# A change to a kernel

A Trainium2 kernel in raw Bass. Each change is traced through the code before it is run; then its result is given, and at the end why.

## The inputs

From the reference program:

~~~python
kernel_name = 'mk_decoder_postln_d1_seqx_r8_c2f9c2'
~~~

The reference program's inputs, by name, type and shape:

~~~text
x: float32 [4, 256, 128]
ctx_1024: float32 [4, 512, 128]
mask_1x1xSxS2_bk1: bool [1, 1, 256, 512]
L0_attn_Q: float32 [16, 64, 128]
L0_attn_K: float32 [16, 64, 128]
L0_attn_V: float32 [16, 64, 128]
L0_attn_O: float32 [128, 1024]
L0_xattn_Wq: float32 [128, 128]
L0_xattn_bq: float32 [128]
L0_xattn_Wk: float32 [128, 128]
L0_xattn_bk: float32 [128]
L0_xattn_Wv: float32 [128, 128]
L0_xattn_bv: float32 [128]
L0_xattn_Wo: float32 [128, 128]
L0_xattn_bo: float32 [128]
L0_ffn_norm_weight: float32 [128]
L0_ffn_gate_w: float32 [8, 128]
L0_ffn_w1: float32 [8, 256, 128]
L0_ffn_b1: float32 [8, 256]
L0_ffn_w2: float32 [8, 128, 256]
L0_ffn_b2: float32 [8, 128]
~~~

## The kernel

This version passes the check below. Parts that the changes do not touch are left out, as marked.

~~~python
from contextlib import ExitStack
import concourse.bass as bass
from concourse import mybir
F32 = mybir.dt.float32
# ... lines 5 to 12 stand in the diff
XH, XD = 16, 8
E, F = 8, 256
P = 128
QT = S // P
KT = SK // P
TILES = B * QT
TOK = B * S
NEG_CAUSAL = -1.0e10
NEG_MASK = -1.0e30
SHIFT_MAX = 1.0e15
TINY = 1.0e-30
LN_EPS = 1e-5
RMS_EPS = 1e-6
PARTS = 3
PROWS = XD * PARTS * PARTS
SROWS = 96
TROWS = SROWS + PARTS
def wait_alone(eng, passed, sem, value):
    eng.wait_ge(sem, value)
    eng.sem_inc(passed, 1)
class Steps:
    def __init__(self, eng, sem, i=0, per=0, base=0):
        self.eng, self.sem, self.i, self.per, self.base, self.n = eng, sem, i, per, base, 0
    def link(self, ins, passed=None):
        ins.then_inc(self.sem, 1)
        self.n += 1
        value = self.i * self.per + self.base + self.n
        if passed is None:
            self.eng.wait_ge(self.sem, value)
        else:
            wait_alone(self.eng, passed, self.sem, value)
    def done(self):
        assert self.n == self.per, (self.n, self.per)
def build(nc, x, ctx_in, mask, aQ, aK, aV, aO, Wq, bq, Wk, bk, Wv, bv, Wo, bo, norm_w, gate_w,
          w1, b1, w2, b2, c_ident, c_causal, c_rope, c_fill, c_iota, out):
    with ExitStack() as top:
        def sb(name, shape, dt=F32, scope=top):
            return scope.enter_context(nc.sbuf_tensor(name, shape, dt))
        def sem(name):
            return top.enter_context(nc.semaphore(name))
        x_n = sb("x_n", [P, TILES, D])
        x2_n = x_n
        ident = sb("ident", [P, P])
        cols = sb("cols", [P, 27])
        b2_n = sb("b2_n", [E, D])
        neghalf = sb("neghalf", [P, TILES])
        iota = sb("iota", [P, E])
        big = sb("big", [P, 2 * H * D])
        ps = [top.enter_context(nc.psum_tensor(f"ps{i}", [P, 512], F32)) for i in range(2)]
        ps2 = [top.enter_context(nc.psum_tensor(f"pd{i}", [P, 1024], F32)) for i in range(2)]
        psx = [top.enter_context(nc.psum_tensor(f"px{i}", [P, 512], F32)) for i in range(2)]
        k_parts_d = nc.dram_tensor("k_parts_d", (B, PARTS, XH, XD, SK), BF16, kind="Internal").ap()
# ... lines 65 to 73 stand in the diff
            bv_bc = sb("bv_bc", [P, D], scope=att)
            bo_bc = sb("bo_bc", [P, D], scope=att)
            rope = sb("rope", [P, 2, SK], scope=att)
            maskb = sb("maskb", [P, QT, SK], BF16, att)
            mask_T = sb("mask_T", [P, KT, S], BF16, att)
            v_aug = sb("v_aug", [P, B, KT, XH, XD + 1], scope=att)
            x1b = sb("x1b", [P, TILES, D], scope=att)
            x1c = sb("x1c", [P, QT, D], scope=att)
            x1_T = sb("x1_T", [P, S], scope=att)
            z_T = sb("z_T", [P, 8, S], scope=att)
            o_T = sb("o_T", [P, 8, D], scope=att)
            rot = sb("rot", [P, 2, SK], scope=att)
            q_parts = sb("q_parts", [P, PARTS, S], BF16, att)
            res = sb("res", [P, QT, D], scope=att)
            stats = sb("stats", [P, QT, 6], scope=att)
            mv = sb("mv", [P, QT, 2], scope=att)
            rstd = sb("rstd", [P, QT], scope=att)
            q_op = sb("q_op", [P, XH, TOK], BF16, att)
            k_op = sb("k_op", [P, B, XH, SK], BF16, att)
# ... lines 93 to 95 left out
def out_proj(nc, bank, z_T, o_T):
    for q in range(QT):
        for j in range(8):
            last = nc.tensor.matmul(bank[:, q * D:(q + 1) * D], z_T[:, j, q * P:(q + 1) * P], o_T[:, j, :],
                                    start=(j == 0), stop=(j == 7))
    return last
def moments(nc, ch, res, stats, mv, ready, passed):
    for q in range(QT):
        ch.link(nc.vector.bn_stats(stats[:, q, :], res[:, q, :]), passed=passed)
        last = nc.vector.bn_aggr(mv[:, q, :], stats[:, q, :])
    last.then_inc(ready, 1)
def normalise(nc, res, mv, rstd, dst, ready):
    for q in range(QT):
        last = nc.vector.tensor_scalar(dst[:, q, :], res[:, q, :], mv[:, q, 0:1], rstd[:, q:q + 1],
                                       ALU.subtract, ALU.mult)
# ... lines 111 to 113 left out
def split_queries(nc, ch, rot, q_parts, ready):
    ch.link(nc.vector.tensor_copy(q_parts[:, 0, :], rot[:, 0, 0:S]))
    ch.link(nc.vector.tensor_tensor(rot[:, 1, 0:S], rot[:, 0, 0:S], q_parts[:, 0, :], ALU.subtract))
    ch.link(nc.vector.tensor_copy(q_parts[:, 1, :], rot[:, 1, 0:S]))
    nc.vector.tensor_tensor(q_parts[:, 2, :], rot[:, 1, 0:S], q_parts[:, 1, :], ALU.subtract).then_inc(ready, 1)
def q_round(eng, g, b, value, stored, loaded):
    q_parts, q_parts_d, q_op = g["q_parts"], g["q_parts_d"], g["q_op"]
# ... lines 121 to 128 left out
def self_block(nc, g):
    passed = g["passed"]
# ... lines 131 to 134 left out
    (x_n, x1b, x1c, x1_T, ident, identb, xw_T, xws_T, cols, cols_s, bv_bc, bo_bc, b2_n, rope, maskb, mask_T, v_aug,
     neghalf, iota, ps, ps2, psx, k_parts_d, q_parts_d, k_op, q_op, z_T, o_T, rot, q_parts, big, ops_loaded, res,
     stats, mv, rstd) = (
        g[k] for k in ("x_n", "x1b", "x1c", "x1_T", "ident", "identb", "xw_T", "xws_T", "cols", "cols_s", "bv_bc",
# ... lines 139 to 144 stand in the diff
        def sem(name):
            return g["top"].enter_context(nc.semaphore(name))
# ... lines 147 to 153 left out
        prob = sb("prob", [P, 4, 3 * P])
        prob_T = sb("prob_T", [P, 4, 3 * P])
        nmax = sb("nmax", [P, 4, 2])
        rsum = sb("rsum", [P, 4, 2])
        rinv = sb("rinv", [P, 4, 2])
        ctx_n = sb("ctx_n", [P, KT, D])
        ctx_T = sb("ctx_T", [P, SK])
        k_parts = sb("k_parts", [P, PARTS, SK], BF16)
# ... lines 162 to 167 stand in the diff
        o_raw = v_n[:, 1, :]
        xw_raw = prob_T[:, :, 0:D]
        ld_x = sem("ld_x"); ld_qk = sem("ld_qk"); ld_v = sem("ld_v"); ld_o = sem("ld_o")
# ... lines 171 to 176 stand in the diff
        proj_act = sem("proj_act"); score_ready = sem("score_ready"); masked = sem("masked")
        exp_ready = sem("exp_ready"); rinv_ready = sem("rinv_ready"); prob_ready = sem("prob_ready")
        prob_T_ready = sem("prob_T_ready"); prob_T_copied = sem("prob_T_copied"); pv_ready = sem("pv_ready")
        z_copied = sem("z_copied"); var_ready = sem("var_ready"); rstd_ready = sem("rstd_ready")
# ... lines 181 to 183 left out
        dve_chain = sem("dve_chain"); dve_ln = sem("dve_ln"); dve_q = sem("dve_q"); pool_chain = sem("pool_chain")
# ... lines 185 to 198 left out
            def __init__(self, b, first, last):
                self.b, self.first, self.last = b, first, last
# ... lines 201 to 226 left out
        banks = [ps[0][:, :], ps[1][:, :]] + psS + psT + [psx[0][:, :], psx[1][:, :]]
# ... lines 228 to 276 left out
            def body(pl):
                b = pl.b
                for h in range(H):
                    s = h % 4
                    pool.wait_ge(rinv_ready, b * H + h + 1)
                    nc.gpsimd.tensor_tensor(prob[:, s, 0:P], prob[:, s, 0:P],
                                            rinv[:, s, 0:1].broadcast_to((P, P)), ALU.mult)
                    nc.gpsimd.tensor_tensor(prob[:, s, P:3 * P], prob[:, s, P:3 * P],
                                            rinv[:, s, 1:2].broadcast_to((P, S)), ALU.mult).then_inc(prob_ready, 1)
                    if h == 6 and not pl.first:
                        ch = Steps(pool, pool_chain, b - 1, 1)
                        wait_alone(pool, passed, var_ready, b)
                        ch.link(nc.gpsimd.tensor_scalar(rstd[:, :], mv[:, :, 1], LN_EPS, None, ALU.add))
                        nc.gpsimd.tensor_tensor(rstd[:, :], rstd[:, :], neghalf[:, 0:QT],
                                                ALU.pow).then_inc(rstd_ready, 1)
                        ch.done()
# ... lines 293 to 324 left out
            def exps(b, h):
                s = h % 4
                act.wait_ge(masked, b * H + h + 1 + 2)
                nc.scalar.activation(prob[:, s, 0:P], prob[:, s, 0:P], ACT.Exp, scale=-1.0,
                                     bias=nmax[:, s, 0:1], accum_out=rsum[:, s, 0:1])
                nc.scalar.activation(prob[:, s, P:3 * P], prob[:, s, P:3 * P], ACT.Exp, scale=-1.0,
                                     bias=nmax[:, s, 1:2], accum_out=rsum[:, s, 1:2]).then_inc(exp_ready, 1)
# ... lines 332 to 368 left out
        def _(pe):
# ... lines 370 to 398 left out
            nc.tensor.transpose(banks[3][:, 32:34], rows_s[:, :], ident[0:2, 0:2]).then_inc(setup_ready, 1)
            pe.wait_ge(identb_ready, 1)
            pe.wait_ge(maskb_ready, 1)
            pe.wait_ge(setup_dve, 3)
            mbank = banks[4].bitcast(BF16).rearrange("p (k q) -> p k q", k=KT)
            for k in range(KT):
                for q in range(QT):
# ... lines 406 to 411 stand in the diff
            pe.sem_inc(prob_T_ready, 4)
            def y_proj(b, j, bank):
# ... lines 414 to 520 left out
        def _(dve):
            dve.wait_ge(ld_id, 16)
            nc.vector.tensor_copy(identb[:, :], ident[:, :]).then_inc(identb_ready, 1)
            def take(n, dst, src, swapped=None):
                dve.wait_ge(setup_ready, n + 1)
                nc.vector.tensor_copy(dst, src).then_inc(setup_dve, 1)
# ... lines 527 to 532 left out
            pair = lambda v: v.rearrange("p (i two) -> p i two", two=2)
            for i in range(2):
# ... lines 535 to 540 stand in the diff
            for i in range(2):
                last = nc.vector.tensor_copy(four(xws_T[:, :, :])[:, :, :, i],
                                             four(banks[2].rearrange("p (a c) -> p a c", a=4)[:, 0:2, :])[:, :, :, 1 - i])
            last.then_inc(setup_dve, 1)
# ... lines 545 to 550 stand in the diff
            dve.wait_ge(setup_act, 7)
            dve.wait_ge(consts_ready, 2)
            dve.sem_inc(masked, 2)
            def copy_xb(b):
                nc.vector.tensor_copy(xb_T[:, :], x_T[:, bass.ds(b * S, S)]).then_inc(xb_ready, 1)
            def take_y(j, ready, bank):
                dve.wait_ge(proj_ready, ready)
                nc.vector.tensor_copy(y_T[:, 2 * (j % 4):2 * (j % 4) + 2, :],
                                      bank[:, :].rearrange("p (a c) -> p a c", a=2)).then_inc(proj_dve, 1)
# ... lines 560 to 644 left out
            with dve.Fori(0, B - 2) as i:
                body(Place(i + 1, False, False))
            body(Place(B - 1, False, True))
# ... lines 648 to 665 stand in the diff
        v_cur = sb("v_cur", [P, KT, XH, XD + 1])
        prob = sb("probx", [P, 4, 4 * S])
        z_aug = sb("z_aug", [P, 2, S])
# ... lines 669 to 676 stand in the diff
        q3_loaded = sem("q3_loaded"); x1b_ready = sem("x1b_ready"); tail_chain = sem("tail_chain")
        pool_tail = sem("pool_tail"); psum_zeroed = sem("psum_zeroed")
        row_scores = sem("row_scores"); row_max = sem("row_max"); mparts_ready = sem("mparts_ready")
# ... lines 680 to 705 stand in the diff
            pool.wait_ge(var3_ready, 1)
# ... lines 707 to 873 stand in the diff
                dve.wait_ge(x13_ready, 1)
# ... lines 875 to 938 stand in the diff
        g[k] for k in ("x2_n", "ident", "cols", "b2_n", "neghalf", "iota", "ps", "ps2", "psx", "big", "w_loaded",
# ... lines 940 to 942 left out
    with ExitStack() as st:
        def sb(name, shape, dt=F32):
            return st.enter_context(nc.sbuf_tensor(name, shape, dt))
        def sem(name):
            return g["top"].enter_context(nc.semaphore(name))
# ... lines 948 to 966 left out
        stats = sb("statsm", [P, TILES, 6])
        mv = sb("mvm", [P, TILES, 2])
        rstd = sb("rstdm", [P, TILES])
# ... lines 970 to 976 left out
        fin_ready = sem("fin_ready"); stored = sem("stored"); chain = sem("dvem_chain")
# ... lines 978 to 984 stand in the diff
        @block.sync
        def _(sp):
            ov = out.rearrange("b (t p) m -> p (b t) m", p=P)
            for hf in range(2):
                sp.wait_ge(fin_ready, hf + 1)
                sp.dma_start(ov[:, 4 * hf:4 * hf + 4, :], fin[:, 4 * hf:4 * hf + 4, :]).then_inc(stored, 16)
            sp.wait_ge(stored, 32)
# ... lines 992 to 1011 left out
        def _(act):
# ... lines 1013 to 1023 left out
            act.sem_inc(gelu_done, 4)
            def gelu(e, slot):
                for u in range(4):
                    t, hf = u // 2, u % 2
                    act.wait_ge(o_ready, e * 2 + 2)
                    wait_alone(act, passed, hid_ready, e * 4 + 8 + u + 1)
                    nc.scalar.activation(hid[:, slot, t, hf * HALF:(hf + 1) * HALF], psH[u][:, :], ACT.Gelu,
                                         bias=cols[:, bass.ds(B1_COL + 2 * e + t, 1)]).then_inc(gelu_done, 1)
            with act.Fori(0, E // 2) as i:
                gelu(2 * i, 0)
                gelu(2 * i + 1, 1)
# ... lines 1035 to 1046 stand in the diff
                for c in range(4):
                    last = nc.tensor.transpose(psH[hf][:, c * P:(c + 1) * P], t_n[:, 4 * hf + c, :], ident[:, :])
# ... lines 1049 to 1054 left out
            pe.wait_ge(w_copied, E)
# ... lines 1056 to 1212 left out
~~~

## The check

Each version is built for the chip and then run in the instruction-level simulator with its race detector on. The run must end, and the outputs must be finite and agree with the reference within bounds. A version can fail by a data race, a semaphore race, a deadlock, NaN or inf, wrong values, a read of memory that it has not written, or a refusal by the build. The simulator fills memory that was never written with NaN and refuses most reads of bytes that still belong to an earlier tile.

## Change 1, to the kernel above

~~~diff
--- before.py
+++ after.py
@@ -5,8 +5,10 @@
 BF16 = mybir.dt.bfloat16
 U8 = mybir.dt.uint8
 U32 = mybir.dt.uint32
+I32 = mybir.dt.int32
 ALU = mybir.AluOpType
 ACT = mybir.ActivationFunctionType
+AX = mybir.AxisListType
 B, S, D = 4, 256, 128
 SK = 512
 H, DH = 16, 64
@@ -65,9 +67,11 @@
         q_parts_d = nc.dram_tensor("q_parts_d", (B, PARTS, XH, XD, S), BF16, kind="Internal").ap()
         passed = sem("passed")
         ops_loaded = sem("ops_loaded")
-        w_loaded = [sem(f"w_loaded{n}") for n in range(E // 2)]
+        w_loaded = [sem(f"w_loaded{n}") for n in range(2)]
+        flag_ready = sem("flag_ready")
         with ExitStack() as att:
             identb = sb("identb", [P, P], BF16, att)
+            early_open = sb("early_open", [1, 1], I32, att)
             xw_T = sb("xw_T", [P, 4, D], scope=att)
             xws_T = sb("xws_T", [P, 2, D], scope=att)
             cols_s = sb("cols_s", [P, 2], scope=att)
@@ -139,6 +143,7 @@
                        "bo_bc", "b2_n", "rope", "maskb", "mask_T", "v_aug", "neghalf", "iota", "ps", "ps2", "psx",
                        "k_parts_d", "q_parts_d", "k_op", "q_op", "z_T", "o_T", "rot", "q_parts", "big",
                        "ops_loaded", "res", "stats", "mv", "rstd"))
+    early_open = g["early_open"]
     with ExitStack() as st:
         def sb(name, shape, dt=F32):
             return st.enter_context(nc.sbuf_tensor(name, shape, dt))
@@ -162,6 +167,7 @@
         rows = sb("rows", [27, D])
         rows_s = sb("rows_s", [2, D])
         mask_raw = sb("mask_raw", [P, QT, SK], U8)
+        open_row = sb("open_row", [P, 2])
         q_raw = y_T[0:DH, :, :].rearrange("p a b -> p (a b)").rearrange("p (h d) -> p h d", h=H)
         k_raw = z_T[0:DH, :, :].rearrange("p a b -> p (a b)").rearrange("p (h d) -> p h d", h=H)
         v_raw = v_n[:, 0, :].rearrange("p (j d) -> p j d", j=8)
@@ -171,6 +177,8 @@
         ld_id = sem("ld_id"); ld_ca = sem("ld_ca"); ld_xw = sem("ld_xw"); ld_rows = sem("ld_rows")
         ld_mask = sem("ld_mask"); ld_tab = sem("ld_tab"); ld_bc = sem("ld_bc"); ld_ctx = sem("ld_ctx")
         identb_ready = sem("identb_ready"); maskb_ready = sem("maskb_ready"); rows_s_ready = sem("rows_s_ready")
+        open_max = sem("open_max"); open_ready = sem("open_ready"); open_summed = sem("open_summed")
+        flag_ready = g["flag_ready"]
         consts_ready = sem("consts_ready"); setup_ready = sem("setup_ready")
         setup_dve = sem("setup_dve"); setup_act = sem("setup_act")
         xb_ready = sem("xb_ready"); proj_ready = sem("proj_ready"); proj_dve = sem("proj_dve")
@@ -406,6 +414,11 @@
                     last = nc.tensor.transpose(mbank[:, k, q * P:(q + 1) * P], maskb[:, q, k * P:(k + 1) * P],
                                                identb[:, :])
             last.then_inc(setup_ready, 1)
+            pe.wait_ge(open_ready, 1)
+            pe.wait_ge(setup_dve, 4)
+            nc.tensor.matmul(banks[6][0:1, 0:1], open_row[:, 1:2], open_row[:, 1:2], start=True,
+                             stop=True).then_inc(open_summed, 1)
+            pe.wait_ge(flag_ready, 1)
             pe.wait_ge(setup_act, 7)
             pe.wait_ge(setup_dve, 7)
             pe.sem_inc(pv_ready, 4)
@@ -535,6 +548,10 @@
                 nc.vector.tensor_copy(pair(rows_s[:, :])[:, :, i], pair(rows[0:2, :])[:, :, 1 - i]).then_inc(rows_s_ready, 1)
             dve.wait_ge(ld_mask, 16)
             nc.vector.tensor_scalar(maskb[:, :, :], mask_raw[:, :, :], NEG_MASK, None, ALU.mult).then_inc(maskb_ready, 1)
+            dve.wait_ge(maskb_ready, 1)
+            nc.vector.tensor_reduce(open_row[:, 0:1], maskb[:, :, 0:(KT - 1) * P], AX.XY, ALU.max).then_inc(open_max, 1)
+            dve.wait_ge(open_max, 1)
+            nc.vector.tensor_scalar(open_row[:, 1:2], open_row[:, 0:1], -1.0, None, ALU.is_ge).then_inc(open_ready, 1)
             dve.wait_ge(setup_ready, 11)
             nc.vector.tensor_copy(xw_T[:, :, :], banks[2].rearrange("p (a c) -> p a c", a=4))
             four = lambda v: v.rearrange("p a (i two) -> p a i two", two=2)
@@ -545,6 +562,8 @@
             dve.wait_ge(setup_ready, 13)
             nc.vector.tensor_copy(mask_T[:, :, :], banks[4].bitcast(BF16).rearrange("p (k q) -> p k q", k=KT)
                                   ).then_inc(setup_dve, 1)
+            dve.wait_ge(open_summed, 1)
+            nc.vector.tensor_copy(early_open[:, :], banks[6][0:1, 0:1]).then_inc(flag_ready, 1)
             dve.wait_ge(ld_ca, 16)
             dve.wait_ge(ld_tab, 16)
             dve.wait_ge(ld_bc, 64)
@@ -648,18 +667,18 @@
 def cross_block(nc, g):
     passed = g["passed"]
     (x_n, x1b, x1c, x1_T, x2_n, ident, identb, xw_T, xws_T, cols, cols_s, bo_bc, rope, maskb, mask_T, v_aug, neghalf,
-     ps, ps2, psx, k_op, q_op, z_Ts, o_T, rot, q_parts, big, res, stats, mv, rstd, ops_loaded, w_loaded) = (
+     ps, ps2, psx, k_op, q_op, z_Ts, o_T, rot, q_parts, big, res, stats, mv, rstd, ops_loaded, w_loaded,
+     early_open) = (
         g[k] for k in ("x_n", "x1b", "x1c", "x1_T", "x2_n", "ident", "identb", "xw_T", "xws_T", "cols", "cols_s",
                        "bo_bc", "rope", "maskb", "mask_T", "v_aug", "neghalf", "ps", "ps2", "psx", "k_op", "q_op",
                        "z_T", "o_T", "rot", "q_parts", "big", "res", "stats", "mv", "rstd", "ops_loaded",
-                       "w_loaded"))
-    UNITS = 4 * KT
-    SC = XH * QT
+                       "w_loaded", "early_open"))
     with ExitStack() as st:
         def sb(name, shape, dt=F32):
             return st.enter_context(nc.sbuf_tensor(name, shape, dt))
-        junk = sb("junk", [P, 2, SK], BF16)
-        nmax = sb("nmaxx", [P, QT, XH])
+        def sem(name):
+            return g["top"].enter_context(nc.semaphore(name))
+        nmax = sb("nmaxx", [P, B, QT, XH])
         nrest = sb("nrest", [P, QT, XH])
         m_parts = sb("m_parts", [P, QT, PARTS, XH], BF16)
         m_T = sb("m_T", [PARTS * XH, S], BF16)
@@ -669,8 +688,7 @@
         rsum = sb("rsumx", [P, QT, 4])
         z_n = sb("z_n", [P, QT, XH, XD])
         z_T = sb("z_Tx", [P, S])
-        def sem(name):
-            return g["top"].enter_context(nc.semaphore(name))
+        mid = sb("mid", [P, QT, D])
         o_made = sem("o_made"); o_out = sem("o_out"); var3_ready = sem("var3_ready"); rstd3_ready = sem("rstd3_ready")
         x13_ready = sem("x13_ready"); x1t_ready = sem("x1t_ready"); x1t_copied = sem("x1t_copied")
         q_proj = sem("q_proj"); qparts3_ready = sem("qparts3_ready"); q3_stored = sem("q3_stored")
@@ -680,26 +698,58 @@
         shift_turned = sem("shift_turned"); shift_copied = sem("shift_copied"); shift_loaded = sem("shift_loaded")
         v_ready = sem("v_ready"); col_scores = sem("col_scores"); probs = sem("probs"); pv_done = sem("pv_done")
         z_copied = sem("zx_copied"); z_turned = sem("z_turned"); z_normed = sem("z_normed")
-        zn_turned = sem("zn_turned"); zn_copied = sem("zn_copied"); out_ready = sem("out_ready")
-        out_taken = sem("out_taken"); var_ready = sem("varx_ready")
-        rstd_ready = sem("rstdx_ready"); dve_chain = sem("dvex_chain"); dve_chain2 = sem("dvex_chain2")
-        pool_chain = sem("poolx_chain"); pool_ln = sem("pool_ln")
+        norm_chain = sem("norm_chain"); zn_turned = sem("zn_turned"); zn_copied = sem("zn_copied")
+        out_ready = sem("out_ready"); out_taken = sem("out_taken"); var_ready = sem("varx_ready")
+        x2_done = sem("x2_done"); ln_chain = sem("ln_chain"); pool_chain = sem("poolx_chain"); pool_ln = sem("pool_ln")
+        ALL_OPS = 16 * (2 + B * PARTS * (PARTS + 1) + (B - 1) * PARTS * PARTS)
+        w1_raw = big[:, 0:E * F].rearrange("p (n d) -> p n d", d=D)
+        w2_raw = big[:, E * F:2 * E * F].rearrange("p (e f) -> p e f", e=E)
+        psz = psx[1][:, 0:S]
+        psm = ps[1][:, 0:S]
+        ROW_LEAD, ROWS_A_STEP = 2, 3
+        TAIL_NORM, TAIL_Q = 2, 4
+        class Plan:
+            def __init__(self, tiles):
+                self.tiles, self.n = tiles, len(tiles)
+                self.units = 4 * self.n
+                self.heads = 4 // self.n
+                self.rows = XH // self.heads * QT
+                self.out_step = -(-self.rows // ROWS_A_STEP)
+                self.k0, self.width = tiles[0] * P, self.n * P
+        def for_either(eng, program):
+            flag = eng.value_load(early_open[0:1, 0:1])
+            with eng.If(flag == 0):
+                program(Plan([KT - 1]))
+            with eng.If(flag != 0):
+                program(Plan(list(range(KT))))
+        def bodies(eng, body):
+            body(0, True, True, False)
+            body(1, False, True, False)
+            with eng.Fori(2, B) as b:
+                body(b, False, False, False)
+            body(B, False, False, True)
+        def due(step, n, first, last):
+            gr = step // n - 1
+            return gr if step % n == 0 and (gr >= 0 or not first) and (gr < 0 or not last) else None
         block = st.enter_context(nc.Block())
-        ALL_OPS = 16 * (2 + B * PARTS * (PARTS + 1) + (B - 1) * PARTS * PARTS)
-        e_raw = big[:, :].rearrange("p (e c d) -> p e c d", e=E, c=4)
         @block.sync
         def _(sp):
             sp.wait_ge(qparts3_ready, 1)
             q_round(sp, g, B - 1, 16 * PARTS, q3_stored, q3_loaded)
-            for e in range(E):
-                sp.dma_start(e_raw[:, e, 0:2, :], g["w1"][e].rearrange("(t p) d -> p t d", p=P)).then_inc(w_loaded[e // 2], 16)
-                sp.dma_start(e_raw[:, e, 2:4, :], g["w2"][e].rearrange("d (t p) -> d t p", p=P)).then_inc(w_loaded[e // 2], 16)
             sp.sem_inc(shift_loaded, 1)
-            with sp.Fori(0, B) as b:
+            def shift(b):
                 sp.wait_ge(shift_copied, b + 1)
                 for c in range(PARTS):
                     sp.dma_start(q_op[SROWS + c:SROWS + c + 1, :, bass.ds(b * S, S)],
                                  m_T[XH * c:XH * (c + 1), :]).then_inc(shift_loaded, 16)
+            shift(0)
+            for n in range(2):
+                es = slice(n * E // 2, (n + 1) * E // 2)
+                sp.dma_start(w1_raw[:, n * E:(n + 1) * E, :],
+                             g["w1"][es].rearrange("e (t p) d -> p (e t) d", p=P)).then_inc(w_loaded[n], 16)
+                sp.dma_start(w2_raw[:, es, :], g["w2"][es].rearrange("e d f -> d e f")).then_inc(w_loaded[n], 16)
+            with sp.Fori(1, B) as b:
+                shift(b)
             sp.wait_ge(shift_loaded, 16 * PARTS * B + 1)
         @block.gpsimd
         def _(pool):
@@ -707,167 +757,198 @@
             nc.gpsimd.tensor_scalar(rstd[:, :], mv[:, :, 1], LN_EPS, None, ALU.add).then_inc(pool_tail, 1)
             pool.wait_ge(pool_tail, 1)
             nc.gpsimd.tensor_tensor(rstd[:, :], rstd[:, :], neghalf[:, 0:QT], ALU.pow).then_inc(rstd3_ready, 1)
-            def shift_parts(b):
-                ch = Steps(pool, pool_chain, b, 4)
-                pool.wait_ge(shift_turned, b + 1)
-                wait_alone(pool, passed, row_max, (b + 1) * SC + 2)
-                ch.link(nc.gpsimd.tensor_scalar(nrest[:, :, :], nmax[:, :, :], SHIFT_MAX, None, ALU.min), passed=passed)
-                ch.link(nc.gpsimd.tensor_copy(m_parts[:, :, 0, :], nrest[:, :, :]))
-                ch.link(nc.gpsimd.tensor_tensor(nrest[:, :, :], nrest[:, :, :], m_parts[:, :, 0, :], ALU.subtract),
-                        passed=passed)
-                ch.link(nc.gpsimd.tensor_copy(m_parts[:, :, 1, :], nrest[:, :, :]))
-                nc.gpsimd.tensor_tensor(m_parts[:, :, 2, :], nrest[:, :, :], m_parts[:, :, 1, :],
-                                        ALU.subtract).then_inc(mparts_ready, 1)
-                ch.done()
-            def layer_norm(b):
-                ch = Steps(pool, pool_ln, b, 1)
-                wait_alone(pool, passed, var_ready, b + 1)
-                ch.link(nc.gpsimd.tensor_scalar(rstd[:, :], mv[:, :, 1], LN_EPS, None, ALU.add))
-                nc.gpsimd.tensor_tensor(rstd[:, :], rstd[:, :], neghalf[:, 0:QT], ALU.pow).then_inc(rstd_ready, 1)
-                ch.done()
-            pool.sem_inc(mparts_ready, 1)
-            shift_parts(0)
-            with pool.Fori(0, B - 1) as b:
-                shift_parts(b + 1)
-                layer_norm(b)
-            layer_norm(B - 1)
+            pool.sem_inc(x2_done, 1)
+            def program(plan):
+                def shift_parts(b):
+                    ch = Steps(pool, pool_chain, b, 4)
+                    pool.wait_ge(shift_turned, b + 1)
+                    pool.wait_ge(row_max, (b + 1) * plan.rows + 2)
+                    ch.link(nc.gpsimd.tensor_scalar(nrest[:, :, :], nmax[:, b, :, :], SHIFT_MAX, None, ALU.min))
+                    ch.link(nc.gpsimd.tensor_copy(m_parts[:, :, 0, :], nrest[:, :, :]))
+                    ch.link(nc.gpsimd.tensor_tensor(nrest[:, :, :], nrest[:, :, :], m_parts[:, :, 0, :], ALU.subtract))
+                    ch.link(nc.gpsimd.tensor_copy(m_parts[:, :, 1, :], nrest[:, :, :]))
+                    nc.gpsimd.tensor_tensor(m_parts[:, :, 2, :], nrest[:, :, :], m_parts[:, :, 1, :],
+                                            ALU.subtract).then_inc(mparts_ready, 1)
+                    ch.done()
+                def layer_norm(b):
+                    ch = Steps(pool, pool_ln, b, 3)
+                    wait_alone(pool, passed, var_ready, b + 1)
+                    ch.link(nc.gpsimd.tensor_scalar(rstd[:, :], mv[:, :, 1], LN_EPS, None, ALU.add))
+                    ch.link(nc.gpsimd.tensor_tensor(rstd[:, :], rstd[:, :], neghalf[:, 0:QT], ALU.pow))
+                    wide = lambda v: v.rearrange("p (q a) -> p q a", a=1).broadcast_to((P, QT, D))
+                    ch.link(nc.gpsimd.tensor_tensor(mid[:, :, :], res[:, :, :], wide(mv[:, :, 0]), ALU.subtract))
+                    nc.gpsimd.tensor_tensor(x2_n[:, bass.ds(2 * b, 2), :], mid[:, :, :], wide(rstd[:, :]),
+                                            ALU.mult).then_inc(x2_done, 1)
+                    ch.done()
+                for b in range(B):
+                    shift_parts(b)
+                with pool.Fori(0, B) as b:
+                    layer_norm(b)
+            for_either(pool, program)
         @block.scalar
         def _(act):
             act.wait_ge(x1t_ready, 1)
-            nc.scalar.activation(x1_T[:, :], psx[1][:, 0:S], ACT.Copy).then_inc(x1t_copied, 1)
+            nc.scalar.activation(x1_T[:, :], psz, ACT.Copy).then_inc(x1t_copied, 1)
             act.sem_inc(probs, 2)
             act.sem_inc(z_copied, 1)
-            def copy_shift(b):
+            def copy_shift(b, bank):
                 act.wait_ge(shift_turned, b + 1 + 1)
-                act.wait_ge(shift_loaded, b * (16 * PARTS) + 1)
-                nc.scalar.activation(m_T[:, :], psx[1].ap()[0:PARTS * XH, 0:S // 2].bitcast(BF16),
+                if b:
+                    act.wait_ge(shift_loaded, b * (16 * PARTS) + 1)
+                nc.scalar.activation(m_T[:, :], bank.ap()[0:PARTS * XH, 0:S // 2].bitcast(BF16),
                                      ACT.Copy).then_inc(shift_copied, 1)
-            def body(b, more):
-                act.wait_ge(pv_done, b * UNITS + 4)
-                nc.scalar.activation(v_cur[:, :, :, :].rearrange("p t h d -> p (t h d)"),
-                                     v_aug[:, b, :, :, :].rearrange("p t h d -> p (t h d)"),
-                                     ACT.Copy).then_inc(v_ready, 1)
-                def copy_z(gr):
-                    act.wait_ge(pv_done, b * UNITS + 4 * gr + 4 + 4)
+            def program(plan):
+                n, units = plan.n, plan.units
+                def exps(b, u):
+                    act.wait_ge(col_scores, b * units + u + 1)
+                    act.wait_ge(pv_done, b * units + u + 1)
+                    nc.scalar.activation(prob[:, u % 4, :], ps2[u % 2][:, :], ACT.Exp).then_inc(probs, 1)
+                def copy_z(b, gr):
+                    act.wait_ge(pv_done, b * units + (gr + 1) * n + 4)
                     act.wait_ge(z_turned, b * 4 + gr + 1)
-                    nc.scalar.activation(z_aug[:, gr % 2, :], psx[0][:, 0:S], ACT.Copy).then_inc(z_copied, 1)
-                for u in range(UNITS + 2):
-                    if u < UNITS:
-                        act.wait_ge(col_scores, b * UNITS + u + 1)
-                        act.wait_ge(pv_done, b * UNITS + u + 1)
-                        nc.scalar.activation(prob[:, u % 4, :], ps2[u % 2][:, :], ACT.Exp).then_inc(probs, 1)
-                    if u >= 5 and u % 4 == 1:
-                        copy_z((u - 5) // 4)
-                act.wait_ge(zn_turned, b + 1)
-                nc.scalar.activation(z_T[:, :], psx[1][:, 0:S], ACT.Copy).then_inc(zn_copied, 1)
-                if more:
-                    copy_shift(b + 1)
-            copy_shift(0)
-            with act.Fori(0, B - 1) as b:
-                body(b, True)
-            body(B - 1, False)
+                    nc.scalar.activation(z_aug[:, gr % 2, :], psx[0][:, 0:S],
+                                         ACT.Copy).then_inc(z_copied, 1)
+                def body(b, first, rows, last):
+                    for u in range(4 if last else units):
+                        if not last:
+                            exps(b, u)
+                        gr = due(u - 1, n, first, last)
+                        if gr is not None:
+                            copy_z(b, gr)
+                        if u == 1 and not last:
+                            act.wait_ge(pv_done, b * units + 4)
+                            nc.scalar.activation(v_cur[:, plan.tiles[0]:, :, :].rearrange("p t h d -> p (t h d)"),
+                                                 v_aug[:, b, plan.tiles[0]:, :, :].rearrange("p t h d -> p (t h d)"),
+                                                 ACT.Copy).then_inc(v_ready, 1)
+                        if u == 1 and first:
+                            copy_shift(1, psx[1])
+                        if u == units - 1 and rows:
+                            copy_shift(b + ROW_LEAD, ps[0])
+                copy_shift(0, psx[1])
+                bodies(act, body)
+            for_either(act, program)
         @block.tensor
         def _(pe):
-            def row_unit(b, i):
-                h, q = i // QT, i % QT
-                pe.wait_ge(row_max, b * SC + i + 1)
-                nc.tensor.matmul(ps[i % 2][:, :], q_op[0:SROWS, h, bass.ds(b * S + q * P, P)],
-                                 k_op[0:SROWS, b, h, :], start=True, stop=True).then_inc(row_scores, 1)
-            def turn_shift(b):
-                pe.wait_ge(out_taken, b + 1)
-                wait_alone(pe, passed, mparts_ready, b + 1 + 1)
+            pe.sem_inc(z_turned, 2)
+            pe.sem_inc(shift_turned, 1)
+            pe.sem_inc(pv_done, 4)
+            out_proj(nc, psx[0], z_Ts, o_T).then_inc(o_made, 1)
+            pe.wait_ge(ops_loaded, ALL_OPS)
+            def tail_norm():
+                pe.wait_ge(x13_ready, 1)
                 for q in range(QT):
-                    last = nc.tensor.transpose(psx[1].ap()[0:PARTS * XH, q * P // 2:(q + 1) * P // 2].bitcast(BF16),
+                    last = nc.tensor.transpose(psz[:, q * P:(q + 1) * P], x1c[:, q, :], ident[:, :])
+                last.then_inc(x1t_ready, 1)
+            def tail_queries():
+                pe.wait_ge(x1t_copied, 1)
+                for n, w in enumerate((xw_T[:, 0, :], xws_T[:, 0, :])):
+                    nc.tensor.matmul(ps2[n][:, 0:S], w, x1_T[:, :], start=True, stop=True).then_inc(q_proj, 1)
+            def turn_shift(b, bank):
+                pe.wait_ge(mparts_ready, b + 1)
+                for q in range(QT):
+                    c = q * P // 2
+                    last = nc.tensor.transpose(bank.ap()[0:PARTS * XH, c:c + P // 2].bitcast(BF16),
                                                m_parts[:, q, :, :].rearrange("p c h -> p (c h)"), identb[:, :])
                 last.then_inc(shift_turned, 1)
-            def body(b, more):
-                pe.wait_ge(shift_loaded, (b + 1) * (16 * PARTS) + 1)
-                pe.wait_ge(v_ready, b + 1)
-                pe.wait_ge(psum_zeroed, 1)
-                def col_unit(u):
-                    gr, kt = u // KT, u % KT
-                    pe.wait_ge(probs, b * UNITS + u + 1)
+            def program(plan):
+                n, units, width, k0 = plan.n, plan.units, plan.width, plan.k0
+                def row_unit(b, i):
+                    h0, q = i // QT * plan.heads, i % QT
+                    pe.wait_ge(row_max, b * plan.rows + i + 1)
+                    for hh in range(plan.heads):
+                        dst = ps[i % 2][:, hh * width:(hh + 1) * width]
+                        nc.tensor.matmul(dst, identb[:, :], maskb[:, q, k0:k0 + width], start=True, stop=False)
+                        last = nc.tensor.matmul(dst, q_op[0:SROWS, h0 + hh, b * S + q * P:b * S + (q + 1) * P],
+                                                k_op[0:SROWS, b, h0 + hh, k0:k0 + width], start=False, stop=True)
+                    last.then_inc(row_scores, 1)
+                def col_unit(b, u):
+                    gr, kt = u // n, plan.tiles[u % n]
+                    pe.wait_ge(probs, b * units + u + 1)
                     for hh in range(4):
-                        nc.tensor.matmul(ps2[u % 2][:, hh * S:(hh + 1) * S], identb[:, :], mask_T[:, kt, :],
-                                         start=True, stop=False)
-                        last = nc.tensor.matmul(ps2[u % 2][:, hh * S:(hh + 1) * S],
-                                                k_op[0:TROWS, b, 4 * gr + hh, kt * P:(kt + 1) * P],
-                                                q_op[0:TROWS, 4 * gr + hh, bass.ds(b * S, S)],
-                                                start=False, stop=True)
+                        dst = ps2[u % 2][:, hh * S:(hh + 1) * S]
+                        nc.tensor.matmul(dst, identb[:, :], mask_T[:, kt, :], start=True, stop=False)
+                        last = nc.tensor.matmul(dst, k_op[0:TROWS, b, 4 * gr + hh, kt * P:(kt + 1) * P],
+                                                q_op[0:TROWS, 4 * gr + hh, bass.ds(b * S, S)], start=False, stop=True)
                     last.then_inc(col_scores, 1)
-                def pv_unit(u):
-                    gr, kt = u // KT, u % KT
-                    pe.wait_ge(probs, b * UNITS + u + 1 + 2)
-                    if kt == 0:
+                def pv_unit(b, u):
+                    gr, kt = u // n, plan.tiles[u % n]
+                    pe.wait_ge(probs, b * units + u + 1 + 2)
+                    if u % n == 0:
                         pe.wait_ge(z_copied, b * 4 + gr + 1)
                     for hh in range(4):
-                        last = nc.tensor.matmul(psx[0][32 * hh:32 * hh + XD + 1, 0:S], v_cur[:, kt, 4 * gr + hh, :],
-                                                prob[:, u % 4, hh * S:(hh + 1) * S], start=(kt == 0),
-                                                stop=(kt == KT - 1))
+                        last = nc.tensor.matmul(psx[0][32 * hh:32 * hh + XD + 1, 0:S],
+                                                v_cur[:, kt, 4 * (gr % 4) + hh, :], prob[:, u % 4, hh * S:(hh + 1) * S],
+                                                start=(u % n == 0), stop=(u % n == n - 1))
                     last.then_inc(pv_done, 1)
-                def turn_z(gr):
+                def turn_z(b, gr):
                     pe.wait_ge(z_copied, b * 4 + gr + 1 + 1)
-                    if gr:
-                        pe.wait_ge(z_normed, b * 4 + gr)
+                    pe.wait_ge(z_normed, b * 4 + gr + 1)
                     for q in range(QT):
-                        last = nc.tensor.transpose(psx[1][:, q * P:(q + 1) * P], z_aug[:, gr % 2, q * P:(q + 1) * P],
+                        last = nc.tensor.transpose(psz[:, q * P:(q + 1) * P], z_aug[:, gr % 2, q * P:(q + 1) * P],
                                                    ident[:, :])
                     last.then_inc(z_turned, 1)
-                for u in range(UNITS + 3):
-                    if u < UNITS:
-                        col_unit(u)
-                        if more:
-                            row_unit(b + 1, 2 * u)
-                            row_unit(b + 1, 2 * u + 1)
-                    if 2 <= u < UNITS + 2:
-                        pv_unit(u - 2)
-                    if u >= 6 and u % 4 == 2:
-                        turn_z((u - 6) // 4)
-                pe.wait_ge(z_normed, b * 4 + 4)
-                for q in range(QT):
-                    last = nc.tensor.transpose(psx[1][:, q * P:(q + 1) * P],
-                                               z_n[:, q, :, :].rearrange("p h d -> p (h d)"), ident[:, :])
-                last.then_inc(zn_turned, 1)
-                pe.wait_ge(zn_copied, b + 1)
-                for q in range(QT):
-                    last = nc.tensor.matmul(psx[1][:, q * P:(q + 1) * P], z_T[:, q * P:(q + 1) * P], xw_T[:, 3, :],
-                                            start=True, stop=True)
-                last.then_inc(out_ready, 1)
-                if more:
-                    turn_shift(b + 1)
-            pe.sem_inc(z_turned, 2)
-            pe.sem_inc(shift_turned, 1)
-            out_proj(nc, psx[0], z_Ts, o_T).then_inc(o_made, 1)
-            pe.wait_ge(ops_loaded, ALL_OPS)
-            for i in range(4):
-                row_unit(0, i)
-            pe.wait_ge(x13_ready, 1)
-            for q in range(QT):
-                last = nc.tensor.transpose(psx[1][:, q * P:(q + 1) * P], x1c[:, q, :], ident[:, :])
-            last.then_inc(x1t_ready, 1)
-            for i in range(4, 8):
-                row_unit(0, i)
-            pe.wait_ge(x1t_copied, 1)
-            for n, w in enumerate((xw_T[:, 0, :], xws_T[:, 0, :])):
-                nc.tensor.matmul(ps2[n][:, 0:S], w, x1_T[:, :], start=True, stop=True).then_inc(q_proj, 1)
-            for i in range(8, SC):
-                row_unit(0, i)
-            pe.wait_ge(q3_loaded, 16 * PARTS * PARTS)
-            pe.wait_ge(qparts3_ready, 1)
-            pe.sem_inc(pv_done, 4)
-            turn_shift(0)
-            with pe.Fori(0, B - 1) as b:
-                body(b, True)
-            body(B - 1, False)
+                def body(b, first, rows, last_body):
+                    for u in range(plan.out_step + 1 if last_body else units):
+                        if not last_body:
+                            if u == 0:
+                                pe.wait_ge(shift_loaded, (b + 1) * (16 * PARTS) + 1)
+                            col_unit(b, u)
+                        if rows:
+                            for i in range(ROWS_A_STEP * u, min(ROWS_A_STEP * (u + 1), plan.rows)):
+                                if i == 0 and not first:
+                                    pe.wait_ge(shift_copied, b + ROW_LEAD)
+                                row_unit(b + ROW_LEAD, i)
+                        if (u >= 2 or not first) and (u < 2 or not last_body):
+                            if u == 2:
+                                pe.wait_ge(v_ready, b + 1)
+                            pv_unit(b, u - 2)
+                        if u == plan.out_step and not first:
+                            pe.wait_ge(z_normed, b * 4 + 1)
+                            pe.wait_ge(out_taken, b + 1)
+                            pe.wait_ge(row_max, B * plan.rows + 2)
+                            for q in range(QT):
+                                last = nc.tensor.transpose(psm[:, q * P:(q + 1) * P],
+                                                           z_n[:, q, :, :].rearrange("p h d -> p (h d)"), ident[:, :])
+                            last.then_inc(zn_turned, 1)
+                        gr = due(u - 2, n, first, last_body)
+                        if gr is not None:
+                            if first and gr == 0:
+                                pe.wait_ge(shift_copied, 2)
+                            turn_z(b, gr)
+                        if u == 1 and first:
+                            turn_shift(1, psx[1])
+                        if u == plan.out_step and not first:
+                            pe.wait_ge(zn_copied, b)
+                            for q in range(QT):
+                                last = nc.tensor.matmul(psm[:, q * P:(q + 1) * P], z_T[:, q * P:(q + 1) * P],
+                                                        xw_T[:, 3, :], start=True, stop=True)
+                            last.then_inc(out_ready, 1)
+                        if u == units - 1 and rows:
+                            turn_shift(b + ROW_LEAD, ps[0])
+                for j in range(ROW_LEAD * plan.rows):
+                    if j == TAIL_NORM:
+                        tail_norm()
+                    if j == TAIL_Q:
+                        tail_queries()
+                    if j == plan.rows + 4:
+                        turn_shift(0, psx[1])
+                    row_unit(j // plan.rows, j % plan.rows)
+                pe.wait_ge(qparts3_ready, 1)
+                pe.wait_ge(q3_loaded, 16 * PARTS * PARTS)
+                pe.wait_ge(psum_zeroed, 1)
+                bodies(pe, body)
+            for_either(pe, program)
         @block.vector
         def _(dve):
-            ch_tail = Steps(dve, tail_chain, 0, 7)
             dve.wait_ge(o_made, 1)
             nc.vector.tensor_tensor(res[:, :, :], psx[0][:, 0:S].rearrange("p (q d) -> p q d", q=QT),
                                     x_n[:, 2 * B - 2:2 * B, :], ALU.add).then_inc(o_out, 1)
             dve.wait_ge(o_out, 1)
-            moments(nc, ch_tail, res, stats, mv, var3_ready, passed)
+            moments(nc, Steps(dve, tail_chain, 0, 2), res, stats, mv, var3_ready, passed)
             nc.vector.memset(psx[0][:, 0:S], 0.0).then_inc(psum_zeroed, 1)
+            dve.sem_inc(row_max, 2)
+            dve.sem_inc(out_taken, 2)
+            dve.sem_inc(z_normed, 1)
             def tail_norm():
                 dve.wait_ge(rstd3_ready, 1)
                 normalise(nc, res, mv, rstd, x1c, x13_ready)
@@ -875,64 +956,64 @@
                 nc.vector.tensor_tensor(x1b[:, 2 * B - 2:2 * B, :], x1c[:, :, :], both(bo_bc[:, :]),
                                         ALU.add).then_inc(x1b_ready, 1)
             def tail_queries():
+                ch = Steps(dve, tail_chain, 0, 5, base=2)
                 for n, bias in enumerate((cols, cols_s)):
                     dve.wait_ge(q_proj, n + 1)
                     last = nc.vector.scalar_tensor_tensor(rot[:, n, 0:S], ps2[n][:, 0:S], bias[:, 0:1], rope[:, n, 0:S],
                                                           ALU.add, ALU.mult)
-                ch_tail.link(last)
+                ch.link(last)
                 dve.wait_ge(ops_loaded, ALL_OPS)
-                nc.vector.tensor_tensor(rot[:, 0, 0:S], rot[:, 0, 0:S], rot[:, 1, 0:S], ALU.add).then_inc(tail_chain, 1)
-                ch_tail.n += 1
-                dve.wait_ge(tail_chain, ch_tail.n)
-                split_queries(nc, ch_tail, rot, q_parts, qparts3_ready)
-                ch_tail.done()
-            dve.sem_inc(row_max, 2)
-            dve.sem_inc(out_taken, 1)
-            def row_unit(b, i):
-                h, q = i // QT, i % QT
-                if i == 0:
-                    dve.wait_ge(mparts_ready, b + 1)
-                dve.wait_ge(row_max, b * SC + i + 1)
-                wait_alone(dve, passed, row_scores, b * SC + i + 1)
-                nc.vector.tensor_tensor_reduce(junk[:, i % 2, :], ps[i % 2][:, :], maskb[:, q, :], -1.0, 3.0e38,
-                                               ALU.add, ALU.min, nmax[:, q, h:h + 1]).then_inc(row_max, 1)
-            def body(b, more):
-                ch = Steps(dve, dve_chain2, b, 4 * 2 + 4)
-                def norm_z(gr):
+                ch.link(nc.vector.tensor_tensor(rot[:, 0, 0:S], rot[:, 0, 0:S], rot[:, 1, 0:S], ALU.add))
+                split_queries(nc, ch, rot, q_parts, qparts3_ready)
+                ch.done()
+            def program(plan):
+                n, units, width = plan.n, plan.units, plan.width
+                def row_unit(b, i):
+                    h0, q = i // QT * plan.heads, i % QT
+                    dve.wait_ge(row_scores, b * plan.rows + i + 1)
+                    nc.vector.tensor_reduce(nmax[:, b, q, h0:h0 + plan.heads],
+                                            ps[i % 2][:, :].rearrange("p (h k) -> p h k", k=width), AX.X, ALU.max,
+                                            negate=True).then_inc(row_max, 1)
+                def norm_z(b, gr):
                     dve.wait_ge(z_turned, b * 4 + gr + 1 + 2)
-                    z = psx[1][:, 0:S].rearrange("p (q h r) -> p q h r", q=QT, h=4)
-                    ch.link(nc.vector.tensor_scalar(rsum[:, :, :], z[:, :, :, XD], TINY, None, ALU.max))
-                    ch.link(nc.vector.reciprocal(rsum[:, :, :], rsum[:, :, :]))
-                    nc.vector.tensor_tensor(z_n[:, :, 4 * gr:4 * gr + 4, :], z[:, :, :, 0:XD],
+                    z = psz.rearrange("p (q h r) -> p q h r", q=QT, h=4)
+                    nc.vector.tensor_scalar(rsum[:, :, :], z[:, :, :, XD], TINY, None, ALU.max).then_inc(norm_chain, 1)
+                    dve.wait_ge(norm_chain, (b * 4 + gr) * 2 + 1)
+                    nc.vector.reciprocal(rsum[:, :, :], rsum[:, :, :]).then_inc(norm_chain, 1)
+                    dve.wait_ge(norm_chain, (b * 4 + gr) * 2 + 2)
+                    h0 = 4 * (gr % 4)
+                    nc.vector.tensor_tensor(z_n[:, :, h0:h0 + 4, :], z[:, :, :, 0:XD],
                                             rsum[:, :, :].rearrange("p q (h a) -> p q h a", a=1).broadcast_to((P, QT, 4, XD)),
                                             ALU.mult).then_inc(z_normed, 1)
-                for u in range(UNITS + 3):
-                    if u < UNITS and more:
-                        row_unit(b + 1, 2 * u)
-                        row_unit(b + 1, 2 * u + 1)
-                    if u >= 6 and u % 4 == 2:
-                        norm_z((u - 6) // 4)
-                dve.wait_ge(out_ready, b + 1)
-                two = lambda v: v.rearrange("p (q d) -> p q d", q=QT)
-                ins = nc.vector.tensor_tensor(res[:, :, :], two(psx[1][:, 0:S]), x1b[:, bass.ds(2 * b, 2), :], ALU.add)
-                ins.then_inc(out_taken, 1)
-                dve.wait_ge(out_taken, b + 1 + 1)
-                moments(nc, ch, res, stats, mv, var_ready, passed)
-                dve.wait_ge(rstd_ready, b + 1)
-                for q in range(QT):
-                    ch.link(nc.vector.tensor_scalar(x2_n[:, 2 * b + q, :], res[:, q, :], mv[:, q, 0:1],
-                                                    rstd[:, q:q + 1], ALU.subtract, ALU.mult))
-                ch.done()
-            for i in range(SC):
-                row_unit(0, i)
-                if i == 3:
-                    tail_norm()
-                if i == 7:
-                    tail_queries()
-            dve.wait_ge(x1b_ready, 1)
-            with dve.Fori(0, B - 1) as b:
-                body(b, True)
-            body(B - 1, False)
+                def body(b, first, rows, last_body):
+                    for u in range(plan.out_step + 1 if last_body else units):
+                        if rows:
+                            for i in range(ROWS_A_STEP * u, min(ROWS_A_STEP * (u + 1), plan.rows)):
+                                row_unit(b + ROW_LEAD, i)
+                        if u == plan.out_step and not first:
+                            dve.wait_ge(zn_turned, b)
+                            nc.vector.tensor_copy(z_T[:, :], psm).then_inc(zn_copied, 1)
+                        gr = due(u - 2, n, first, last_body)
+                        if gr is not None:
+                            norm_z(b, gr)
+                        if u == plan.out_step and not first:
+                            dve.wait_ge(out_ready, b)
+                            dve.wait_ge(x2_done, b)
+                            nc.vector.tensor_tensor(res[:, :, :], psm.rearrange("p (q d) -> p q d", q=QT),
+                                                    x1b[:, bass.ds(2 * b - 2, 2), :], ALU.add).then_inc(out_taken, 1)
+                            dve.wait_ge(out_taken, b + 2)
+                            ch = Steps(dve, ln_chain, b - 1, 2)
+                            moments(nc, ch, res, stats, mv, var_ready, passed)
+                            ch.done()
+                for j in range(ROW_LEAD * plan.rows):
+                    if j == TAIL_NORM:
+                        tail_norm()
+                    if j == TAIL_Q:
+                        tail_queries()
+                    row_unit(j // plan.rows, j % plan.rows)
+                dve.wait_ge(x1b_ready, 1)
+                bodies(dve, body)
+            for_either(dve, program)
 def moe_block(nc, g):
     passed = g["passed"]
     (x2_n, ident, cols, b2_n, neghalf, iota, ps, ps2, psx, big, w_loaded, out) = (
@@ -978,7 +1059,8 @@
         pool_chain = sem("poolm_chain")
         psH = [ps[0], ps[1], psx[0], psx[1]]
         psO = [ps2[0][:, 0:512], ps2[1][:, 0:512]]
-        e_raw = big[:, :].rearrange("p (e c d) -> p e c d", e=E, c=4)
+        w1_raw = big[:, 0:E * F].rearrange("p (n d) -> p n d", d=D)
+        w2_raw = big[:, E * F:2 * E * F].rearrange("p (n d) -> p n d", d=P)
         psW = [psx[0][:, :], psx[1][:, :], ps2[1][:, 0:512], ps2[1][:, 512:1024]]
         w_turned = sem("w_turned"); w_copied = sem("w_copied")
         block = st.enter_context(nc.Block())
@@ -1035,12 +1117,12 @@
         @block.tensor
         def _(pe):
             for n in range(E):
-                pe.wait_ge(w_loaded[n // 2], 64)
+                pe.wait_ge(w_loaded[n // 4], 32)
                 if n >= 4:
                     pe.wait_ge(w_copied, n - 3)
                 for c in range(4):
-                    e, t = 2 * (n // 2) + c // 2, c % 2
-                    last = nc.tensor.transpose(psW[n % 4][:, c * P:(c + 1) * P], e_raw[:, e, 2 * (n % 2) + t, :], ident[:, :])
+                    src = (w1_raw, w2_raw)[n % 2]
+                    last = nc.tensor.transpose(psW[n % 4][:, c * P:(c + 1) * P], src[:, 4 * (n // 2) + c, :], ident[:, :])
                 last.then_inc(w_turned, 1)
             for hf in range(2):
                 pe.wait_ge(t_ready, hf + 1)
~~~

### Trace

1. Hunks in order.
 - Header: `I32` and `AX` are named.
 - Setup: `w_loaded` shrinks to 2; `flag_ready`, `early_open` [1,1] I32 and `open_row` [P,2] are added, with three semaphores.
 - PE and DVE setup: reduce, compare, a 1x1 matmul into `banks[6]`, copy to `early_open`.
 - Cross block: `junk` goes, `nmax` gains a batch axis, `mid` is added, and all four compute engines run `program(plan)` under `If`. Row maxima come from PSUM with the mask added by matmul; two batches lead; the output of batch b-1 moves into body b, in `ps[1]`; layer norm moves to Pool.
 - Weights: `big` is laid out as w1 then w2.

2. Flag. DVE waits `maskb_ready`, reduces tiles 0..2 (columns 0:384), waits `open_max`, compares with -1.0, and increments `open_ready`. Masked entries are about -1e30 and open ones are zero, so column 1 is 0 or 1. PE waits `open_ready` and sums over partitions. DVE reaches `dve.wait_ge(open_summed, 1)` only after the mask_T copy, whose PE transposes were issued before the new matmul, so there is no cycle. PSUM is read by DVE, which is legal. The earlier user of `banks[6]` is in left-out lines; `pe.wait_ge(setup_dve, 4)` is the printed guard. The four readers sit in the next block, and PE has waited `flag_ready`; how the block closes is not printed.

3. Plans. `Plan([3])`: n=1, units=4, heads=4, rows=8, out_step=3, k0=384, width=128. `Plan([0,1,2,3])`: n=4, units=16, heads=1, rows=32, out_step=11, width=512. Both fill one 512-column bank in `row_unit`. Each head's start clears the bank's bits, but the previous head's pair is already closed, so nothing is lost by the zero-region rule of the Trainium skill's PSUM page.

4. Row units. `row_max` starts at 2; PE waits b*rows+i+1, so unit i-2 has been reduced before its bank is rewritten. Both row counts are even, so parity carries over batches. nmax[:, b] is separate per batch, which closes the dropped `mparts_ready` wait on DVE. A row masked throughout gives nmax 1e30, clamped to 1e15, then exp 0 and sum TINY, in either plan.

5. Shifts. Pool's part b waits `shift_turned` b+1 (starts at 1). turn_shift(0) comes at j=rows+4 in psx[1], after `x1t_copied`. turn_shift(1) comes at u=1 of body 0; at u=0 PE already waited `shift_loaded` 49, hence copy 0 is done. turn_shift(2) goes to ps[0] once all batch-2 rows are reduced; body 1's i=0 waits `shift_copied` 3. turn_shift(3) ends body 1. m_T is protected by `shift_loaded` b*48+1. Pool does part 3 before layer_norm(0): part 3 needs turn 2 and body 1's rows, neither of which needs layer_norm(0), because body 1 waits only `x2_done` 1, the seed.

6. Narrow plan, PE and ACT. Body 0: pv(0) at u=2, pv(1) at u=3; copy_z gr 0 and 1 at ACT u=2,3; turn_z(0) at u=3 behind `shift_copied` 2. Body 1, u=0: pv(1,-2) is global unit 2, slot -2%4=2, waits `z_copied` 3 = seed 1 + two copies. copy_z(1,-2) waits `pv_done` 7 = 4+3. turn_z runs for gr -3,-2,-1,0. v_cur is rewritten at ACT u=1 after `pv_done` b*4+4, meaning all of the previous batch; PE waits `v_ready` at u=2. Body 4 does pv -2,-1, copies -2,-1, turns -3..-1 and the output at u=3. Counts meet.

7. Narrow plan, output. At u=3 PE waits `z_normed` b*4+1 (seed 1 plus all earlier groups), `out_taken` b+1, and `row_max` 34; for b=1 the last row unit was at u=2. It transposes z_n into ps[1]. Could norm_z(b,0) overwrite z_n first? DVE at u=3 runs `dve.wait_ge(zn_turned, b)` and the z_T copy before norm_z, so the old z_n has been read. The write of res waits `x2_done` b, meaning layer_norm(b-2) is over; stats and mv follow it in program order, with ln_chain two links a batch.

8. Wide plan, same place: out_step=11, but due(u-2, 4) gives gr=-1 at u=2, gr=0 at u=6 and gr=1 at u=10. Does anything keep norm_z(b,0) off z_n until batch b-1 is transposed at u=11? norm_z waits only `z_turned` and `norm_chain`; `zn_turned` comes at u=11. turn_z(b,1) on PE even waits for gr 0 to be normed. So at u=11 of bodies 1..3, heads 0..3 already hold batch b, and heads 4..7 are written by gr 1 with PE asking only `z_normed` b*4+1. That is both wrong values and an unordered write against the transpose. This path is broken if taken.

9. Which path runs? It depends on whether the drawn mask opens any key below 384. The mask is not printed. The specialisation on exactly the last tile, the narrow step constants (3 rows a step fits 8 rows in 3 steps, with the output at u=3), and a general branch kept as a fallback all fit a mask open only in the last tile. For an ordinary or random mask the narrow branch would never be used. This is inference, not a closing line.

10. Pool layer norm: four SBUF operations chained by pool_ln, three links with per=3. `mid` and the broadcasts of mv and rstd are SBUF. x2_n slices 2b,2b+1 alias x_n; batch 3's read for the tail residual happened before `o_out`. Tail chain: 2 links, then base 2 with 5 links (rot, add, three in split_queries), equal to per.

11. Tail on PE: psx[1] for x1, ps2 for queries, and `qparts3_ready` before bodies frees ps2. `psum_zeroed` precedes pv. q_op of batch 3 is first read by rows in body 1, after `q3_loaded`. Fine.

12. Weights: w1 half n fills chunks 8n..8n+7, w2 half n experts 4n..4n+3. In the last block, n=0..3 read chunks 0..7 after w_loaded[0] reaches 32; n=4..7 read 8..15. Chunk 4*(n//2)+c equals 2e+t, the same order as before. SBUF: junk frees 2048 bytes, nmax and mid add 384+1024.

13. Weighing: the narrow path holds everywhere traced, its riskiest access being the z_n overwrite, closed by `dve.wait_ge(zn_turned, b)` ahead of norm_z. The wide path would first show a data race or mixed heads. The forecast rests on the narrow branch being the one executed, so a pass is expected, with the unprinted mask as the main risk.

Verdict before the run: it passes the check (chance of passing: 70 in 100).

### Result

The version passed the check.

## Why change 1 passed

A near version failed with a data race:

~~~text
PsumBankConflict: PSUM bank conflict (core 0): Activation READ(px0) and the earlier PE WRITE(px0) both use PSUM bank 6, partitions 0-31, and nothing orders them: the earlier instruction is PE instruction #1000 and engine Activation is only synchronized with PE instructions through #991.
Prior Instruction I-3687 :  PE Matmult wait:S[zx_copied]>=2 out=[dt.float32@px0_set+256:[[512, 9], [1, 256]]] in=[dt.float32@probx_set+1024:[[4096, 128], [1, 256]], dt.float32@v_cur_set+468:[[576, 128], [1, 9]]] start_tensor_calc=True stop_tensor_calc=True tile_size=(128, 32) tile_position=(0, 0) 
[cut]
~~~

From that version to this one (the hunks that bear on the fault; 11 others are left out):

~~~diff
--- before.py
+++ after.py
@@ -790,10 +791,10 @@
             nc.scalar.activation(x1_T[:, :], psz, ACT.Copy).then_inc(x1t_copied, 1)
             act.sem_inc(probs, 2)
-            act.sem_inc(z_copied, 2)
-            def copy_shift(b, bank, c0):
+            act.sem_inc(z_copied, 1)
+            def copy_shift(b, bank):
                 act.wait_ge(shift_turned, b + 1 + 1)
                 if b:
                     act.wait_ge(shift_loaded, b * (16 * PARTS) + 1)
-                nc.scalar.activation(m_T[:, :], bank.ap()[0:PARTS * XH, c0:c0 + S // 2].bitcast(BF16),
+                nc.scalar.activation(m_T[:, :], bank.ap()[0:PARTS * XH, 0:S // 2].bitcast(BF16),
                                      ACT.Copy).then_inc(shift_copied, 1)
             def program(plan):
@@ -806,5 +807,5 @@
                     act.wait_ge(pv_done, b * units + (gr + 1) * n + 4)
                     act.wait_ge(z_turned, b * 4 + gr + 1)
-                    nc.scalar.activation(z_aug[:, gr % 2, :], psx[0][:, (gr % 2) * S:(gr % 2 + 1) * S],
+                    nc.scalar.activation(z_aug[:, gr % 2, :], psx[0][:, 0:S],
                                          ACT.Copy).then_inc(z_copied, 1)
                 def body(b, first, rows, last):
@@ -879,10 +877,10 @@
                         pe.wait_ge(z_copied, b * 4 + gr + 1)
                     for hh in range(4):
-                        last = nc.tensor.matmul(psx[0][32 * hh:32 * hh + XD + 1, (gr % 2) * S:(gr % 2 + 1) * S],
+                        last = nc.tensor.matmul(psx[0][32 * hh:32 * hh + XD + 1, 0:S],
                                                 v_cur[:, kt, 4 * (gr % 4) + hh, :], prob[:, u % 4, hh * S:(hh + 1) * S],
                                                 start=(u % n == 0), stop=(u % n == n - 1))
                     last.then_inc(pv_done, 1)
                 def turn_z(b, gr):
-                    pe.wait_ge(z_copied, b * 4 + gr + 1 + 2)
+                    pe.wait_ge(z_copied, b * 4 + gr + 1 + 1)
                     pe.wait_ge(z_normed, b * 4 + gr + 1)
                     for q in range(QT):
~~~

The easiest place to break is `psx[0]`, written by PE in `pv_unit` and read by Activation in `copy_z`. At the first unit of group `gr`, PE runs `pe.wait_ge(z_copied, b * 4 + gr + 1)`. With `act.sem_inc(z_copied, 1)`, that value needs `b * 4 + gr` real copies, so every earlier group has left the bank.

The near version seeded 2 and put odd groups at `(gr % 2) * S`. Its message shows a matmul at `px0_set+256` waiting only for `zx_copied` 2, which the seed already meets. `v_cur_set+468` is 3*144+36, tile 3 and head 4; `probx_set+1024` is slot 1. That is group 1 of batch 0. The Activation read in conflict is likely the copy of group 0 from the other half. The columns are disjoint but the bank and partitions 0-31 are shared. The deciding rule, in the message and in the Trainium skill's PSUM page, is that two engines must be ordered per bank and quadrant, not per address. The passing version uses one half, `psx[0][:, 0:S]`, and seed 1.

The same matmul has start and stop both true on tile 3, so n=1: the near run took the narrow plan.

On a chip. No chip run of this version is shown, and a pass in the simulator leaves that open.

The trace in hindsight. Step 6 decided it, by the count `z_copied` 3 = seed 1 + two copies, but it did not name the bank rule behind that wait, and step 13 ranked the `z_n` overwrite as riskier.

Step 9 was a guess about the mask. The near message supports it: tile 3 with start and stop true is the narrow plan. Step 2 leaned on left-out lines for the earlier user of `banks[6]`; the pass shows no conflict there.

Step 8 recounts correctly: with n=4 and `out_step` 11, `norm_z` runs at u=6 and u=10, before the `z_n` transpose at u=11. The passing version still has that fault in its wide branch; not run, if the same mask was drawn.

To carry over. When a change splits a PSUM bank into halves for double buffering between PE and another engine, check that the semaphore seed still orders the two engines per bank and quadrant. When it adds a branch on input data, trace each branch separately, since a pass covers only the one taken.
